# A change to a kernel

A Trainium2 kernel in raw Bass. Each change is traced through the code before it is run; then its result is given, and at the end why.

## The inputs

From the reference program:

~~~python
kernel_name = 'mk_vit_tower_d1_tok_img512_r4_c966cf'
~~~

The reference program's inputs, by name, type and shape:

~~~text
x: float32 [64, 3, 224, 224]
L0_tok_W: float32 [128, 2352]
L0_tok_b: float32 [128]
L0_tok_class_token: float32 [1, 128]
L0_tok_pos_embed: float32 [65, 128]
L0_attn_Wq: float32 [128, 128]
L0_attn_bq: float32 [128]
L0_attn_Wk: float32 [128, 128]
L0_attn_bk: float32 [128]
L0_attn_Wv: float32 [128, 128]
L0_attn_bv: float32 [128]
L0_attn_Wo: float32 [128, 128]
L0_attn_bo: float32 [128]
L0_ffn_ln_scale: float32 [128]
L0_ffn_ln_bias: float32 [128]
L0_ffn_shared_in_w: float32 [512, 128]
L0_ffn_shared_out_w: float32 [128, 256]
L0_ffn_shared_out_b: float32 [128]
L0_ffn_expert_in_w: float32 [512, 128]
L0_ffn_expert_out_weight: float32 [8, 128, 256]
L0_ffn_expert_out_bias: float32 [8, 128]
L0_ffn_group_gate_w: float32 [2, 128]
L0_ffn_expert_gate_w: float32 [8, 128]
L0_ffn_group_bias: float32 [2]
L0_ffn_expert_bias: float32 [8]
~~~

## The kernel

This version passes the check below. Parts that the changes do not touch are left out, as marked.

~~~python
from contextlib import ExitStack
import numpy as np
import concourse.bass as bass
from concourse import mybir
F32 = mybir.dt.float32
F32R = mybir.dt.float32r
ALU = mybir.AluOpType
ACT = mybir.ActivationFunctionType
AX = mybir.AxisListType
IMAGES, CHANNELS, SIDE, GRID = 64, 3, 224, 8
PATCH = SIDE // GRID
NPATCH = GRID * GRID
SEQ = NPATCH + 1
D = 128
IN_D = CHANNELS * PATCH * PATCH
NMAIN = IN_D // 128
NTAIL = IN_D - NMAIN * 128
GROUP_IMAGES = 8
GROUPS = IMAGES // GROUP_IMAGES
TOK = GROUP_IMAGES * NPATCH
TILES = TOK // 128
HEADS, DH = 8, 16
HP = HEADS // 2
H = 256
HC = H // 128
EXPERTS, EG = 8, 4
NGATE = 2 + EXPERTS
ATTN_EPS = 1e-6
LN_EPS = 1e-5
AHEAD = 6
PIECES = [(j, j + 3) for j in range(0, NMAIN, 3)]
C_ID, C_PAR, C_TRI, C_THR, C_HROW, C_HMASK, C_PMASK = 0, 128, 130, 146, 150, 158, 286
C_B2, C_HEAD, C_SLIDE = 302, 304, 312
NCONST = 312 + 2 * IMAGES - 2
V_POS, V_TOK_B, V_BK, V_BV, V_SCALE, V_BIAS = NCONST, NCONST + 64, NCONST + 65, NCONST + 66, NCONST + 67, NCONST + 68
NCOLS = NCONST + 69
# ... lines 37 to 51 left out
class Event:
    def __init__(self, ctx, nc, name, per=1):
        self.sem = ctx.enter_context(nc.semaphore(name))
        self.per = per
def need(engine, event, g, k=None):
    value = event.per * g + (event.per if k is None else k)
    if isinstance(value, int) and value <= 0:
        return
    engine.wait_ge(event.sem, value)
def vit_tower(nc, A, out):
    ctx = ExitStack()
    with ctx:
        def sb(name, shape, dt=F32):
            return ctx.enter_context(nc.sbuf_tensor(name, shape, dt))
        def ps(name, shape):
            return ctx.enter_context(nc.psum_tensor(name, shape, F32))
        def ev(name, per=1):
            return Event(ctx, nc, name, per)
# ... lines 70 to 77 left out
        w_sout = sb("w_sout", [128, HC, D])
        w_eout_lo = sb("w_eout_lo", [128, HC, EXPERTS, D], F32R)
        w_eout_hi = sb("w_eout_hi", [128, HC, EXPERTS, D], F32R)
        out_bias = sb("out_bias", [EXPERTS + 1, D])
        w_attn = sb("w_attn", [128, 4, D])
        wq, wk, wv, wo = (w_attn[:, i, :] for i in range(4))
        ident = const[:, C_ID:C_ID + 128]
# ... lines 85 to 96 left out
        hn_t = sb("hn_t", [128, TOK])
# ... lines 98 to 143 left out
        count_t = sb("count_t", [EXPERTS + 1, TOK])
        silu = [sb(f"silu{i}", [128, TOK]) for i in range(2)]
        hidden = sb("hidden", [128, HC, TOK])
# ... lines 147 to 187 left out
        scores = ps("scores", [128, 2, 512])
        B0 = ps("B0", [128, 512])
        B1 = ps("B1", [128, 512])
        O = ps("O", [128, 512])
        C0 = ps("C0", [128, 512])
        C1 = ps("C1", [128, 512])
        w_piece = [ev(f"w_piece{i}", 0) for i in range(len(PIECES))]
# ... lines 195 to 209 left out
        exp_done, psum_done = ev("exp_done", 2 * TILES), ev("psum_done", TILES)
        sum_done, rec_done = ev("sum_done", 2), ev("rec_done", 2)
        pt_full, pt_done, pv_full = ev("pt_full", TILES), ev("pt_done", TILES), ev("pv_full", TILES)
        pcls_done, acls_done = ev("pcls_done", 2), ev("acls_done", 4)
        o1_done, attn_done = ev("o1_done", 4), ev("attn_done", 8)
        ot_full, ot_done, y_full = ev("ot_full"), ev("ot_done"), ev("y_full")
        hbo_done, h2_done = ev("hbo_done"), ev("h2_done")
        bn2_done, mv2_step = ev("bn2_done", TILES), ev("mv2_step", 6)
        var2_done, rstd2_done = ev("var2_done"), ev("rstd2_done")
        z_done, zt_full, zt_done = ev("z_done", TILES), ev("zt_full"), ev("zt_done", 2)
        zlo_done = ev("zlo_done")
        hhi_done, hlo_done = ev("hhi_done", HC), ev("hlo_done", HC)
        whi_done, wlo_done = ev("whi_done", 0), ev("wlo_done", 0)
        g_full, shift_done, rexp_done = ev("g_full"), ev("shift_done"), ev("rexp_done")
        route_step, comb_done, count_done = ev("route_step", 17), ev("comb_done"), ev("count_done")
        cnt_full, cnt_done = ev("cnt_full"), ev("cnt_done")
        ina_full, inb_full = ev("ina_full", 4), ev("inb_full", 4)
        silu_done, hid_done = ev("silu_done", 4), ev("hid_done", 4)
        sh_full, ysh_done = ev("sh_full"), ev("ysh_done")
        e_full, prod_done = ev("e_full", 2 * TILES), ev("prod_done", 2 * TILES)
        tree1_done, tree2_done, tree_done = ev("tree1_done", TILES), ev("tree2_done", TILES), ev("tree_done", TILES)
        yout_done = ev("yout_done")
        table_done = ev("table_done", 2)
        pool_init = ev("pool_init", 0)
        hcls_step, cpow_step = ev("hcls_step", 0), ev("cpow_step", 0)
        cpe, cact, cdve = ev("cpe", 0), ev("cact", 0), ev("cdve", 0)
        tpe, tact, tdve, tpool = ev("tpe", 0), ev("tact", 0), ev("tdve", 0), ev("tpool", 0)
        POOL_INIT = 4
        first_loads = [(w_patch_tail[:, :], A["w_patch_tail"]), (const[:, :], A["const"])]
        row_loads = [(hidden[:, 0, :], A["rows"].to_broadcast([128, 4 * D])), (w_attn[:, :, :], A["w_attn"]),
                     (bq_row[:, :], A["bq_row"].to_broadcast([128, D]))]
        ffn_loads = [(w_in_raw[0][:, :], A["w_in"][:, 0]), (w_in_raw[1][:, :], A["w_in"][:, 1]),
                     (w_eout_raw[0][:, :, :], A["w_eout"][:, 0].rearrange("p (a e) d -> p a (e d)", e=EG)),
                     (w_eout_raw[1][:, :, :], A["w_eout"][:, 1].rearrange("p (a e) d -> p a (e d)", e=EG)),
                     (w_gate[:, :], A["w_gate"]), (gate_b[:, :], A["gate_b"].to_broadcast([128, NGATE])),
                     (w_sout[:, :, :], A["w_sout"]), (out_bias[:, :], A["out_bias"])]
        FIRST, ROW, FFN = 16 * len(first_loads), 16 * len(row_loads), 16 * len(ffn_loads)
        def groups(engine, body):
            body(0, 0)
            body(1, 1)
            with engine.Fori(2, GROUPS - 3, 2) as g:
                body(g, 0)
                body(g + 1, 1)
            body(GROUPS - 2, 0)
            body(GROUPS - 1, 1)
        def has_next(g):
            return not (isinstance(g, int) and g == GROUPS - 1)
        def has_last(g):
            return not (isinstance(g, int) and g == 0)
        def out_rows(g, b2):
            rows = out.rearrange("(g t b) n d -> g b n t d", t=TILES, b=2)
            return rows[bass.ds(g, 1), b2, 1:SEQ, :, :].rearrange("g n t d -> (g n) t d")
        def prob_bank(p):
            return (B0, B1, B0, B0)[p]
        def is_class(g):
            return isinstance(g, int) and g == GROUPS
        def ffn_banks(g, k):
            if is_class(g):
                bank = (O, acc)[k % 2]
                return bank[:, 0:64], bank[:, 64:128]
            return (C0, C1) if k % 2 == 0 else (scores[:, 0, :], scores[:, 1, :])
        def is_int(g, value):
            return isinstance(g, int) and g == value
        def z_bank(g):
            return C0 if is_int(g, 0) else B1
        def gate_bank(g):
            return B0 if is_class(g) else C1
        def count_bank(g):
            return B0[:, 128:256] if is_class(g) else B1
        def shared_bank(g):
            return B0[:, 256:384] if is_class(g) else C0
        def expert_bank(u):
            return (C1, scores[:, 0, :], scores[:, 1, :], C0)[u % 4]
        block = ctx.enter_context(nc.Block())
        @block.sync
        def _(sp):
            def load_x(g):
                for i, (a, b) in enumerate(PIECES):
                    need(sp, x_used, g - 1, i + 1)
                    src = A["x_main"][bass.ds(g, 1), :, a:b, :].rearrange("g p j t -> (g p) j t")
                    sp.dma_start(x_main[:, a:b, :], src).then_inc(x_in[i].sem, 16)
                need(sp, acc_full, g - 1)
                src = A["x_tail"][bass.ds(g, 1), :, :].rearrange("g p t -> (g p) t")
                sp.dma_start(x_tail[:, :], src).then_inc(x_in[-1].sem, 16)
            def store(g):
                need(sp, yout_done, g)
                for b2 in range(2):
                    sp.dma_start(out_rows(g, b2), y_out[64 * b2:64 * b2 + 64, :].rearrange("n (t d) -> n t d", d=D))\
                        .then_inc(stored.sem, 16)
            load_x(0)
            load_x(1)
            for dst, src in ffn_loads:
                sp.dma_start(dst, src).then_inc(w_ffn.sem, 16)
            load_x(2)
            load_x(3)
            with sp.Fori(4, GROUPS) as g:
                store(g - 4)
                load_x(g)
            for g in range(GROUPS - 4, GROUPS):
                store(g)
            need(sp, yout_done, GROUPS)
            sp.dma_start(out[:, 0, :], y_cls[0:IMAGES, 0:D]).then_inc(stored.sem, 16)
            sp.wait_ge(stored.sem, 32 * GROUPS + 16)
        @block.tensor
        def _(pe):
            mm = nc.tensor.matmul
            def transposes(dst, tiles, rows=128):
                for t, src in enumerate(tiles):
                    last = nc.tensor.transpose(dst[0:rows, t * 128:(t + 1) * 128], src, ident)
                return last
            def patch(g, j0, j1):
                if j0 == 0:
                    need(pe, hT_done, g - 1)
                for j in range(j0, j1):
                    for i, (a, _) in enumerate(PIECES):
                        if j == a:
                            need(pe, x_in[i], g)
                            if isinstance(g, int) and g == 0:
                                pe.wait_ge(w_piece[i].sem, 16)
                    if j < NMAIN:
                        last = mm(acc[:, :], w_patch[:, j, :], x_main[:, j, :], start=(j == 0), stop=False)
                        if any(j == b - 1 for _, b in PIECES):
                            last.then_inc(x_used.sem, 1)
                    else:
                        need(pe, x_in[-1], g)
                        mm(acc[:, :], w_patch_tail[:, :], x_tail[:, :], start=False, stop=True)\
                            .then_inc(acc_full.sem, 1)
            def to_natural(g):
                need(pe, hT_done, g)
                if not (isinstance(g, int) and g <= 1):
                    need(pe, hid_done, g - 2)
                transposes(C1, [h_t[:, t * 128:(t + 1) * 128] for t in range(TILES)]).then_inc(nat_full.sem, 1)
            def normed_t(g):
                need(pe, hn_done, g)
                need(pe, ot_done, g - 1)
                transposes(B1, [hn_nat[:, t * 128:(t + 1) * 128] for t in range(TILES)]).then_inc(hnt_full.sem, 1)
            def k_proj(g):
                need(pe, hnt_done, g)
                if not is_int(g, 1):
                    need(pe, zt_done, g - 1)
                mm(B1[:, :], wk[:, :], hn_t[:, :], start=True, stop=True).then_inc(k_full.sem, 1)
            def q_proj(g):
                need(pe, h2_done, g - 1)
                for t in range(TILES):
                    last = mm(B0[:, t * D:(t + 1) * D], hn_t[:, t * 128:(t + 1) * 128], wq[:, :], start=True, stop=True)
                last.then_inc(q_full.sem, 1)
            def k_sums(g):
                need(pe, kt_done, g)
                need(pe, o1_done, g - 1)
                for t in range(TILES):
                    last = mm(O[:, t * 16:(t + 1) * 16], k_t[:, t * 128:(t + 1) * 128], k_sel[:, :], start=True, stop=True)
                last.then_inc(ks_full.sem, 1)
            def v_proj(g):
                need(pe, qraw_done, g)
                for t in range(TILES):
                    last = mm(B0[:, t * D:(t + 1) * D], hn_t[:, t * 128:(t + 1) * 128], wv[:, :], start=True, stop=True)
                last.then_inc(v_full.sem, 1)
            def q_transpose(g):
                need(pe, qn_done, g)
                need(pe, kbd_done, g)
                transposes(B1, [q_nat[:, t * 128:(t + 1) * 128] for t in range(TILES)]).then_inc(qt_full.sem, 1)
# ... lines 371 to 382 left out
            def prob_transpose(g, p):
                need(pe, exp_done, g, 2 * p + 2)
                dst = prob_bank(p)
                if p == 0:
                    need(pe, v_done, g)
                elif p == 1:
                    need(pe, q_done, g)
                else:
                    need(pe, pt_done, g, (1, 3)[p - 2])
                transposes(dst, [probs[p % 2][:, hp, :] for hp in range(HP)]).then_inc(pt_full.sem, 1)
            def prob_v(g, p):
                need(pe, pt_done, g, p + 1)
                if p == 0:
                    need(pe, v_done, g)
                    need(pe, cscore_done, g)
                elif p == 2:
                    need(pe, o1_done, g, 2)
                for hp in range(HP):
                    c = (p % 2) * 256 + hp * 64
                    pair = v_bd[:, bass.ds(g * TILES + p, 1), hp, :, :].rearrange("p a b c -> p (a b c)")
                    last = mm(O[:, c:c + 64], probs_t[p % 2][:, hp * 128:(hp + 1) * 128], pair, start=True, stop=True)
                last.then_inc(pv_full.sem, 1)
            def attn_transpose(g):
                need(pe, attn_done, g)
                need(pe, pt_done, g, 2)
                if has_last(g):
                    need(pe, cnt_done, g - 1)
                transposes(B1, [attn_nat[:, t].rearrange("p h e d -> p (h e d)") for t in range(TILES)])\
                    .then_inc(ot_full.sem, 1)
            def out_proj(g):
                need(pe, ot_done, g)
                need(pe, pt_done, g)
                for t in range(TILES):
                    last = mm(B0[:, t * D:(t + 1) * D], attn_t[:, t * 128:(t + 1) * 128], wo[:, :],
                              start=True, stop=True)
                last.then_inc(y_full.sem, 1)
            def z_transpose(g):
                need(pe, z_done, g)
                if has_next(g):
                    need(pe, hnt_done, g + 1)
                transposes(z_bank(g), [z_nat[:, t * 128:(t + 1) * 128] for t in range(TILES)]).then_inc(zt_full.sem, 1)
            def gates(g, tiles, rows):
                need(pe, zt_done, g)
                if not is_class(g):
                    need(pe, prod_done, g - 1, 5)
                for t in range(tiles):
                    last = mm(gate_bank(g)[0:rows, t * NGATE:(t + 1) * NGATE], z_t[:, t * 128:t * 128 + rows], w_gate[:, :],
                              start=True, stop=True)
                last.then_inc(g_full.sem, 1)
            def ffn_in(g, k, n):
                net, c = k // 2, k % 2
                a_bank, b_bank = ffn_banks(g, k)
                if is_class(g) and k < 2:
                    pass
                elif k == 0:
                    need(pe, route_step, g, 2)
                    need(pe, prod_done, g - 1)
                elif k == 1:
                    need(pe, sub_done, g)
                else:
                    need(pe, hid_done, g, k - 1)
                need(pe, zlo_done, g)
                for bank, first, full in ((a_bank, c * 128, ina_full), (b_bank, H + c * 128, inb_full)):
                    cols = slice(first, first + 128)
                    mm(bank[:, 0:n], w_in_hi[:, net, cols], z_hi[:, 0:n], start=True, stop=False)
                    mm(bank[:, 0:n], w_in_hi[:, net, cols], z_lo[:, 0:n], start=False, stop=False)
                    mm(bank[:, 0:n], w_in_lo[:, net, cols], z_hi[:, 0:n], start=False, stop=True)\
                        .then_inc(full.sem, 1)
            def counts(g, tiles, rows):
                need(pe, count_done, g)
                if isinstance(g, int) and g == GROUPS - 1:
                    need(pe, zt_done, g)
                elif not is_class(g):
                    need(pe, pt_done, g + 1, 2)
                else:
                    need(pe, route_step, g, 2)
                for t in range(tiles):
                    last = nc.tensor.transpose(count_bank(g)[0:EXPERTS + 1, t * 128:t * 128 + rows], count[0:rows, t, :],
                                               ident[0:rows, 0:rows])
                last.then_inc(cnt_full.sem, 1)
            def shared_out(g, t, rows, final):
                if t == 0:
                    need(pe, hid_done, g)
                    need(pe, cnt_done, g)
                cols = slice(t * 128, t * 128 + rows)
                dst = shared_bank(g)[0:rows, t * D:(t + 1) * D]
                for c in range(HC):
                    mm(dst, hidden[:, c, cols], w_sout[:, c, :], start=(c == 0), stop=False)
                last = mm(dst, count_t[:, cols], out_bias[:, :], start=False, stop=True)
                if final:
                    last.then_inc(sh_full.sem, 1)
            def expert(g, u, rows):
                t, half = u // 2, u % 2
                if u == 0:
                    need(pe, hlo_done, g)
                    if not (isinstance(g, int) and g >= GROUPS - 2):
                        need(pe, nat_done, g + 2)
                elif u == 1 and not (isinstance(g, int) and g >= GROUPS - 1):
                    need(pe, sub_done, g + 1)
                elif u == 3:
                    need(pe, ysh_done, g)
                elif u >= 4:
                    need(pe, prod_done, g, u - 3)
                if isinstance(g, int) and g == GROUPS:
                    need(pe, prod_done, g - 1)
                dst = expert_bank(u)
                cols = slice(t * 128, t * 128 + rows)
                for c in range(HC):
                    w_hi, w_lo = (w[:, c, half * EG:(half + 1) * EG, :].rearrange("p e d -> p (e d)")
                                  for w in (w_eout_hi, w_eout_lo))
                    h_hi, h_lo = hidden_hi[:, c, cols], hidden_lo[:, c, cols]
                    mm(dst[0:rows, :], h_hi, w_hi, start=(c == 0), stop=False)
                    mm(dst[0:rows, :], h_hi, w_lo, start=False, stop=False)
                    last = mm(dst[0:rows, :], h_lo, w_hi, start=False, stop=(c == HC - 1))
                last.then_inc(e_full.sem, 1)
            def class_scores():
                need(pe, cscore_done, GROUPS - 1)
                need(pe, hT_done, GROUPS - 1)
                for half in range(2):
                    last = nc.tensor.transpose(acc[:, half * 128:(half + 1) * 128],
                                               cls_scores[:, half * 128:(half + 1) * 128], ident)
                last.then_inc(tpe.sem, 1)
            def class_probs():
                pe.wait_ge(tdve.sem, 11)
                for half in range(2):
                    last = nc.tensor.transpose(acc[:, 256 + half * 128:256 + (half + 1) * 128],
                                               tc_prob[:, 2 * half:2 * half + 2, :].rearrange("p b m -> p (b m)"), ident)
                last.then_inc(tpe.sem, 1)
            def class_values(half):
                if half == 0:
                    pe.wait_ge(tact.sem, 3)
                    mm(acc[0:IMAGES, 0:D], tc_pcc_bd[:, :, :, :].rearrange("p a b c -> p (a b c)"), v_cls_rows[:, :],
                       start=True, stop=False)
                pe.wait_ge(tdve.sem, 12 + half)
                pe.wait_ge(tpool.sem, 1 + half)
                for pair in range(16 * half, 16 * half + 16):
                    first = C_SLIDE + IMAGES - 2 - 2 * pair
                    last = mm(acc[0:IMAGES, 0:D], const[:, first:first + IMAGES], tc_pv[:, pair, :],
                              start=False, stop=(pair == IMAGES // 2 - 1))
                if half:
                    last.then_inc(tpe.sem, 1)
            def class_attn_t():
                pe.wait_ge(tact.sem, 4)
                nc.tensor.transpose(acc[:, 256:256 + IMAGES], tc_attn[:, :], ident[0:IMAGES, 0:IMAGES])\
                    .then_inc(tpe.sem, 1)
            def class_out():
                pe.wait_ge(tact.sem, 5)
                mm(acc[0:IMAGES, 128:256], tc_attn_t[:, :], wo[:, :], start=True, stop=True).then_inc(tpe.sem, 1)
            patch(0, 0, 12)
            pe.wait_ge(w_first.sem, FIRST)
            pe.wait_ge(w_row.sem, ROW)
            pe.wait_ge(hcls_step.sem, 4)
            nc.tensor.transpose(B1[:, 0:128], hn_cls[:, :], ident).then_inc(cpe.sem, 1)
            patch(0, 12, 14)
            pe.wait_ge(cact.sem, 1)
            mm(O[:, 0:128], hn_cls_t[:, :], wq[:, :], start=True, stop=True)
            mm(O[:, 128:256], hn_cls_t[:, :], wk[:, :], start=True, stop=True)
            mm(O[:, 256:384], hn_cls_t[:, :], wv[:, :], start=True, stop=True)
            mm(O[:, 384:512], bv_col[:, 0:1].to_broadcast([128, 128]), wo[:, :], start=True, stop=True)\
                .then_inc(cpe.sem, 1)
            patch(0, 14, 17)
            pe.wait_ge(cdve.sem, 9)
            nc.tensor.transpose(C0[:, 0:128], k_cls[:, :], ident)
            nc.tensor.transpose(C0[:, 128:256], qn_cls[:, :], ident).then_inc(cpe.sem, 1)
            patch(0, 17, NMAIN + 1)
            to_natural(0)
            patch(1, 0, AHEAD)
            normed_t(0)
            def body(g, par):
                nxt, last = has_next(g), has_last(g)
                ahead = 0 if last else AHEAD
                def fill(j0, j1):
                    if nxt and j1 > ahead:
                        patch(g + 1, max(j0, ahead), j1)
                k_proj(g)
                if last and not is_int(g, 1):
                    gates(g - 1, TILES, 128)
                q_proj(g)
# ... lines 561 to 567 left out
                if last:
                    ffn_in(g - 1, 0, TOK)
                    ffn_in(g - 1, 1, TOK)
                if not nxt:
                    class_scores()
                q_transpose(g)
# ... lines 574 to 584 left out
                score(g, 2)
                fill(6, 9)
                prob_transpose(g, 1)
                fill(9, 10)
                if not nxt:
                    expert(g - 1, 0, 128)
                prob_v(g, 1)
                if not nxt:
                    class_probs()
                score(g, 3)
                fill(10, 13)
                if not nxt:
                    counts(g - 1, TILES, 128)
                prob_transpose(g, 2)
                if nxt and last:
                    counts(g - 1, TILES, 128)
                fill(13, 14)
                if not nxt:
                    shared_out(g - 1, 0, 128, False)
                    shared_out(g - 1, 1, 128, False)
                    shared_out(g - 1, 2, 128, False)
                prob_v(g, 2)
                fill(14, 18)
                prob_transpose(g, 3)
                fill(18, NMAIN + 1)
                if nxt and last:
                    shared_out(g - 1, 0, 128, False)
                    shared_out(g - 1, 1, 128, False)
                elif not nxt:
                    shared_out(g - 1, 3, 128, True)
                    expert(g - 1, 1, 128)
                prob_v(g, 3)
                if nxt:
                    to_natural(g + 1)
                if nxt and last:
                    shared_out(g - 1, 2, 128, False)
                    shared_out(g - 1, 3, 128, True)
                    expert(g - 1, 0, 128)
                elif not nxt:
                    expert(g - 1, 2, 128)
                attn_transpose(g)
                if nxt and last:
                    expert(g - 1, 1, 128)
                out_proj(g)
                if nxt and last:
                    expert(g - 1, 2, 128)
                if nxt:
                    normed_t(g + 1)
                if last:
                    expert(g - 1, 3, 128)
                if last:
                    expert(g - 1, 4, 128)
                if nxt and last:
                    expert(g - 1, 5, 128)
                if last:
                    z_transpose(g)
                if not nxt:
                    class_values(0)
                    expert(g - 1, 5, 128)
                if last:
                    expert(g - 1, 6, 128)
                if not nxt:
                    class_values(1)
                if last:
                    expert(g - 1, 7, 128)
                if not nxt:
                    class_attn_t()
            pe.wait_ge(cdve.sem, 19)
            groups(pe, body)
            L = GROUPS - 1
            gates(L, TILES, 128)
            class_out()
            for k in range(4):
                ffn_in(L, k, TOK)
            counts(L, TILES, 128)
            for t in range(TILES):
                shared_out(L, t, 128, t == TILES - 1)
            need(pe, z_done, GROUPS, 1)
            nc.tensor.transpose(B1[:, 0:IMAGES], z_nat[0:IMAGES, 0:128], ident[0:IMAGES, 0:IMAGES])\
                .then_inc(zt_full.sem, 1)
            expert(L, 0, 128)
            gates(GROUPS, 1, IMAGES)
            for u in range(1, 4):
                expert(L, u, 128)
            ffn_in(GROUPS, 0, IMAGES)
            ffn_in(GROUPS, 1, IMAGES)
            expert(L, 4, 128)
            expert(L, 5, 128)
            ffn_in(GROUPS, 2, IMAGES)
            ffn_in(GROUPS, 3, IMAGES)
            counts(GROUPS, 1, IMAGES)
            expert(L, 6, 128)
            expert(L, 7, 128)
            shared_out(GROUPS, 0, IMAGES, True)
            expert(GROUPS, 0, IMAGES)
            expert(GROUPS, 1, IMAGES)
        @block.scalar
        def _(act):
            def go(dst, src, func=ACT.Copy, **kw):
                return nc.scalar.activation(dst, src, func, **kw)
            def load_table(g, k, func):
                need(act, table_done, g, k)
                go(table_row[:, :], const[:, 0:1], func).then_inc(table_done.sem, 1)
            def natural(g, par):
                need(act, nat_full, g)
                need(act, h2_done, g - 2)
                go(h_nat[par][:, :], C1[:, :]).then_inc(nat_done.sem, 1)
            def normed_t(g):
                need(act, hnt_full, g)
                go(hn_t[:, :], B1[:, :]).then_inc(hnt_done.sem, 1)
            def k_plain(g):
                need(act, k_full, g)
                go(k_t[:, :], B1[:, :], ACT.Relu, bias=bk_col[:, 0:1]).then_inc(kt_done.sem, 1)
            def q_masked(g):
                need(act, qt_full, g)
                for e in range(2):
                    go(q_mask[:, :, e, :], B1[:, :].rearrange("p (b n) -> p b n", n=NPATCH),
                       scale=const[:, C_PAR + e:C_PAR + e + 1]).then_inc(q_done.sem, 1)
            def v_blocks(g):
                need(act, v_full, g)
                for b2 in range(2):
                    r = slice(64 * b2, 64 * b2 + 64)
                    go(v_bd[r, bass.ds(g * TILES, TILES), :, b2, :], B0[r, :].rearrange("p (a h c) -> p a h c", h=HP, c=32))\
                        .then_inc(v_done.sem, 1)
            def k_blocks(g):
                need(act, k_full, g)
                for hp in range(HP):
                    r = slice(32 * hp, 32 * hp + 32)
                    go(k_bd[r, :, hp, 0:NPATCH], B1[r, :].rearrange("p (b m) -> p b m", m=NPATCH), ACT.Relu,
                       bias=bk_col[r, 0:1])\
                        .then_inc(kbd_done.sem, 1)
            def exps(g, p):
                need(act, sub_done, g, p + 1)
                need(act, pt_full, *((g, p - 1) if p >= 2 else (g - 1, p + 3)))
                need(act, psum_done, *((g, p - 1) if p >= 2 else (g - 1, p + 3)))
                need(act, pcls_done, g - 1, p // 2 + 1)
                go(probs[p % 2][:, :, :].rearrange("p h (b m) -> p h b m", b=2),
                   shift[p % 2][:, :, :, 0:NPATCH].rearrange("p b h m -> p h b m"), ACT.Exp).then_inc(exp_done.sem, 1)
                go(exp_cls[:, p], shift[p % 2][:, :, :, NPATCH].rearrange("p b h -> p h b"), ACT.Exp)\
                    .then_inc(exp_done.sem, 1)
            def probs_out(g, p):
                need(act, pt_full, g, p + 1)
                if p >= 2:
                    need(act, pv_full, g, p - 1)
                go(probs_t[p % 2][:, :], prob_bank(p)[:, :]).then_inc(pt_done.sem, 1)
            def attn_out(g):
                need(act, ot_full, g)
                go(attn_t[:, :], B1[:, :]).then_inc(ot_done.sem, 1)
            def z_out(g, n):
                need(act, zt_full, g)
                need(act, inb_full, g - 1)
                for dst in (z_hi, z_t):
                    go(dst[:, 0:n], z_bank(g)[:, 0:n], ACT.Identity, scale=ln_scale[:, 0:1], bias=ln_bias[:, 0:1])\
                        .then_inc(zt_done.sem, 1)
            def hidden_high(g, c, n):
                need(act, hid_done, g, HC + c + 1)
                if is_class(g):
                    need(act, e_full, g - 1, 2)
                go(hidden_hi[:, c, 0:n], silu[c][:, 0:n]).then_inc(hhi_done.sem, 1)
            def route_exp(g, tiles, rows):
                need(act, shift_done, g)
                go(e_exp[0:rows, 0:2 * tiles, :], e_shift[0:rows, 0:2 * tiles, :], ACT.Exp).then_inc(rexp_done.sem, 1)
            def silus(g, k, n):
                need(act, inb_full if is_class(g) else ina_full, g, k + 1)
                if k >= 2:
                    need(act, hid_done, g, k - 1)
                else:
                    need(act, hlo_done, g - 1, k + 1)
                go(silu[k % 2][:, 0:n], ffn_banks(g, k)[0][:, 0:n], ACT.Silu).then_inc(silu_done.sem, 1)
            def counts_out(g, n):
                need(act, cnt_full, g)
                go(count_t[:, 0:n], count_bank(g)[0:EXPERTS + 1, 0:n]).then_inc(cnt_done.sem, 1)
            for i, (a, b) in enumerate(PIECES):
                act.dma_start(w_patch[:, a:b, :], A["w_patch"][:, a:b, :]).then_inc(w_piece[i].sem, 16)
                if i == 1:
                    for dst, src in first_loads:
                        act.dma_start(dst, src).then_inc(w_first.sem, 16)
                elif i == 3:
                    for dst, src in row_loads:
                        act.dma_start(dst, src).then_inc(w_row.sem, 16)
            act.wait_ge(cpe.sem, 1)
            go(hn_cls_t[:, :], B1[:, 0:128]).then_inc(cact.sem, 1)
            act.wait_ge(cpe.sem, 3)
            go(k_cls_t[:, :], C0[:, 0:1]).then_inc(cact.sem, 1)
            go(qn_cls_t[:, :], C0[:, 128:129]).then_inc(cact.sem, 1)
            act.wait_ge(pool_init.sem, POOL_INIT)
            act.wait_ge(cact.sem, 3)
            for hp in range(HP):
                r = slice(32 * hp, 32 * hp + 32)
                go(k_bd[r, :, hp, NPATCH:SEQ], k_cls_t[r, 0:1].unsqueeze(2).to_broadcast([32, GROUP_IMAGES, 1]))\
                    .then_inc(cact.sem, 1)
            natural(0, 0)
            normed_t(0)
            def body(g, par):
                nxt, last = has_next(g), has_last(g)
                load_table(g, 0, ACT.Silu if last else ACT.Relu)
                k_plain(g)
                k_blocks(g)
# ... lines 783 to 797 left out
                probs_out(g, 0)
                if not nxt:
                    act.wait_ge(tdve.sem, 4)
                    go(tc_exp[:, :, :], tc_shift[:, :, :], ACT.Exp).then_inc(tact.sem, 1)
                    go(tc_cc_exp[:, :], tc_cc[:, :], ACT.Exp).then_inc(tact.sem, 1)
                if last:
                    hidden_high(g - 1, 1, TOK)
                    route_exp(g - 1, TILES, 128)
                else:
                    act.wait_ge(w_ffn.sem, FFN)
                    for i in range(2):
                        go(w_in_hi[:, i], w_in_raw[i][:, :]).then_inc(whi_done.sem, 1)
                exps(g, 2)
                probs_out(g, 1)
                if not nxt:
                    act.wait_ge(tpe.sem, 2)
                    go(tc_prob_t[:, :], acc[:, 256:512]).then_inc(tact.sem, 1)
                    counts_out(g - 1, TOK)
                exps(g, 3)
                probs_out(g, 2)
                if nxt and last:
                    counts_out(g - 1, TOK)
                probs_out(g, 3)
                if nxt:
                    natural(g + 1, 1 - par)
                attn_out(g)
                if nxt:
                    normed_t(g + 1)
                if last:
                    z_out(g, TOK)
                    if not nxt:
                        act.wait_ge(tpe.sem, 3)
                        go(tc_attn[:, :], acc[0:IMAGES, 0:D]).then_inc(tact.sem, 1)
                        act.wait_ge(tpe.sem, 4)
                        go(tc_attn_t[:, :], acc[:, 256:256 + IMAGES]).then_inc(tact.sem, 1)
                else:
                    for c in range(HC):
                        go(w_eout_hi[:, c].rearrange("p e d -> p (e d)"), w_eout_raw[c].rearrange("p a b -> p (a b)"))\
                            .then_inc(whi_done.sem, 1)
            groups(act, body)
            L = GROUPS - 1
            load_table(L, 2, ACT.Silu)
            for k in range(4):
                silus(L, k, TOK)
            load_table(L, 3, ACT.Exp)
            counts_out(L, TOK)
            hidden_high(L, 0, TOK)
            hidden_high(L, 1, TOK)
            route_exp(L, TILES, 128)
            z_out(GROUPS, IMAGES)
            route_exp(GROUPS, 1, IMAGES)
            load_table(L, 4, ACT.Silu)
            for k in range(4):
                silus(GROUPS, k, IMAGES)
            hidden_high(GROUPS, 0, IMAGES)
            hidden_high(GROUPS, 1, IMAGES)
            counts_out(GROUPS, IMAGES)
        @block.vector
        def _(dve):
            v = nc.vector
            def bcast(ap, n):
                return ap.unsqueeze(len(ap.shape)).to_broadcast(list(ap.shape) + [n])
            def moments(src, stats, m, var, scale, offset, bn_done, step, var_done, g, tiles, rows):
                r, T = slice(0, rows), slice(0, tiles)
                for t in range(tiles):
                    v.bn_stats(stats[r, t, :], src[r, t * 128:(t + 1) * 128]).then_inc(bn_done.sem, 1)
                need(dve, bn_done, g, tiles)
                v.tensor_tensor(m[r, 1, T], stats[r, T, 1], stats[r, T, 4], ALU.add).then_inc(step.sem, 1)
                v.tensor_tensor(m[r, 2, T], stats[r, T, 1], stats[r, T, 4], ALU.subtract).then_inc(step.sem, 1)
                v.tensor_tensor(m[r, 3, T], stats[r, T, 2], stats[r, T, 5], ALU.add).then_inc(step.sem, 1)
                need(dve, step, g, 2)
                v.tensor_scalar(m[r, 0, T], m[r, 1, T], 0.5, None, ALU.mult).then_inc(step.sem, 1)
                v.scalar_tensor_tensor(m[r, 4, T], m[r, 2, T], D / 4.0, m[r, 2, T], ALU.mult, ALU.mult)\
                    .then_inc(step.sem, 1)
                need(dve, step, g, 5)
                v.tensor_tensor(m[r, 5, T], m[r, 3, T], m[r, 4, T], ALU.add).then_inc(step.sem, 1)
                need(dve, step, g, 6)
                v.tensor_scalar(var[r, T], m[r, 5, T], scale / D, offset, ALU.mult, ALU.add).then_inc(var_done.sem, 1)
            def normalise(dst, src, mv, rstd, done, tiles, rows):
                for t in range(tiles):
                    v.tensor_scalar(dst[0:rows, t * 128:(t + 1) * 128], src[0:rows, t * 128:(t + 1) * 128],
                                    mv[0:rows, 0, t:t + 1], rstd[0:rows, t:t + 1], ALU.subtract, ALU.mult)\
                        .then_inc(done.sem, 1)
            def tokens(g):
                need(dve, acc_full, g)
                v.scalar_tensor_tensor(h_t[:, :].rearrange("p (b n) -> p b n", n=NPATCH),
                                       acc[:, :].rearrange("p (b n) -> p b n", n=NPATCH), tok_b[:, 0:1],
                                       pos_t[:, :].unsqueeze(1).to_broadcast([128, GROUP_IMAGES, NPATCH]),
                                       ALU.add, ALU.mult).then_inc(hT_done.sem, 1)
            def norm1(g, par):
                need(dve, nat_done, g)
                moments(h_nat[par], stats1, mv1, var1, 1.0, LN_EPS, bn1_done, mv1_step, var1_done, g, TILES, 128)
            def norm1_scale(g, par):
                need(dve, rstd1_done, g)
                normalise(hn_nat, h_nat[par], mv1, rstd1, hn_done, TILES, 128)
            def q_add(g):
                need(dve, q_full, g)
                need(dve, qt_full, g - 1)
                v.tensor_tensor(q_nat[:, :].rearrange("p (t d) -> p t d", d=D),
                                B0[:, :].rearrange("p (t d) -> p t d", d=D),
                                bq_row[:, :].unsqueeze(1).to_broadcast([128, TILES, D]), ALU.add)\
                    .then_inc(qraw_done.sem, 1)
# ... lines 900 to 913 left out
            def row_maxes(g, p):
                need(dve, s_full, g, p + 1)
                s = scores[:, :, 0:HP * SEQ].rearrange("p b (h m) -> p b h m", m=SEQ)
                v.tensor_reduce(row_max[p % 2][:, :, :], s, AX.X, ALU.max).then_inc(max_done.sem, 1)
                need(dve, max_done, g, p + 1)
                need(dve, exp_done, *((g, 2 * (p - 1)) if p >= 2 else (g - 1, 2 * (p + 3))))
                v.tensor_tensor(shift[p % 2][:, :, :, :], s, bcast(row_max[p % 2][:, :, :], SEQ), ALU.subtract)\
                    .then_inc(sub_done.sem, 1)
            def row_sums(g, p):
# ... lines 923 to 925 left out
                if p % 2:
                    half = p // 2
                    pair = slice(2 * half, 2 * half + 2)
                    need(dve, psum_done, g, p + 1)
                    v.tensor_tensor(row_sum[:, pair], patch_sum[:, pair], exp_cls[:, pair], ALU.add)\
# ... lines 931 to 935 left out
            def attn_scale(g, half):
                need(dve, pv_full, g, 2 * half + 2)
                need(dve, rec_done, g, half + 1)
                o = O[:, :].rearrange("p (a b e d) -> p a b e d", a=8, b=2, e=2)
                for e in range(2):
                    r = slice(64 * e, 64 * e + 64)
                    rec = row_rec[r, 2 * half:2 * half + 2].rearrange("p a h b -> p (a h) b")
                    v.tensor_tensor(attn_patch[half][r], o[r, :, :, e, :], bcast(rec, DH), ALU.mult)\
                        .then_inc(o1_done.sem, 1)
# ... lines 945 to 956 left out
            def residual(g, par):
                need(dve, y_full, g)
                need(dve, hbo_done, g)
                v.tensor_tensor(h2[par][:, :], B0[:, :], h_nat[par][:, :], ALU.add).then_inc(h2_done.sem, 1)
            def norm2(g, src, tiles, rows):
                need(dve, h2_done, g)
                moments(src, stats2, mv2, var2, 1.0 + LN_EPS, LN_EPS * LN_EPS, bn2_done, mv2_step, var2_done, g, tiles,
                        rows)
            def norm2_scale(g, src, tiles, rows):
                need(dve, rstd2_done, g)
                normalise(z_nat, src, mv2, rstd2, z_done, tiles, rows)
            def logits(g, tiles, rows):
                r, T, S = slice(0, rows), tiles, 2 * tiles
                gates_ps = gate_bank(g)[r, 0:T * NGATE].rearrange("p (t n) -> p t n", n=NGATE)
                gb = gate_b[r, :].unsqueeze(1).to_broadcast([rows, T, NGATE])
                need(dve, g_full, g)
                v.tensor_tensor(g_logit[r, 0:T], gates_ps[:, :, 0:2], gb[:, :, 0:2], ALU.add).then_inc(route_step.sem, 1)
                v.tensor_tensor(e_logit[r, 0:S].rearrange("p (t a) e -> p t (a e)", a=2), gates_ps[:, :, 2:NGATE],
                                gb[:, :, 2:NGATE], ALU.add).then_inc(route_step.sem, 1)
            def choose(g, tiles, rows):
                def chained(ins):
                    nonlocal n
                    ins.then_inc(route_step.sem, 1)
                    n += 1
                    need(dve, route_step, g, n)
# ... lines 982 to 1005 left out
                def chained(ins):
                    nonlocal n
                    ins.then_inc(route_step.sem, 1)
                    n += 1
                    need(dve, route_step, g, n)
# ... lines 1011 to 1027 left out
            def hidden_mul(g, k, n):
                net, c = k // 2, k % 2
                need(dve, silu_done, g, k + 1)
                need(dve, inb_full, g, k + 1)
                dst = silu[c] if net else hidden[:, c]
                v.tensor_tensor(dst[:, 0:n], silu[k % 2][:, 0:n], ffn_banks(g, k)[1][:, 0:n], ALU.mult)\
                    .then_inc(hid_done.sem, 1)
            def shared_add(g, src, tiles, rows):
                need(dve, sh_full, g)
                if not is_class(g):
                    need(dve, stored, g - 1)
                dst = y_cls if is_class(g) else y_out
                v.tensor_tensor(dst[0:rows, 0:tiles * D], shared_bank(g)[0:rows, 0:tiles * D],
                                src[0:rows, 0:tiles * D], ALU.add).then_inc(ysh_done.sem, 1)
# ... lines 1042 to 1055 left out
            def output(g, tiles, rows):
                need(dve, ysh_done, g)
                need(dve, tree_done, g, tiles)
                y = y_cls if is_class(g) else y_out
                v.tensor_tensor(y[0:rows, 0:tiles * D], y[0:rows, 0:tiles * D],
                                (routed_cls if is_class(g) else routed)[0:rows, 0:tiles].rearrange("p t d -> p (t d)"), ALU.add).then_inc(yout_done.sem, 1)
            dve.wait_ge(w_first.sem, FIRST)
            dve.wait_ge(w_row.sem, ROW)
# ... lines 1064 to 1114 left out
            def class_max():
                dve.wait_ge(tpe.sem, 1)
                s = acc[:, 0:256].rearrange("p (a m) -> p a m", m=NPATCH)
                v.tensor_reduce(tc_max0[:, :], s, AX.X, ALU.max).then_inc(tdve.sem, 1)
                dve.wait_ge(tdve.sem, 1)
                v.tensor_scalar(tc_max[:, :], tc_max0[:, :], cc_col[:, 0:1], None, ALU.max).then_inc(tdve.sem, 1)
                dve.wait_ge(tdve.sem, 2)
                v.tensor_tensor(tc_shift[:, :, :], s, bcast(tc_max[:, :], NPATCH), ALU.subtract)\
                    .then_inc(tdve.sem, 1)
                v.tensor_scalar(tc_cc[:, :], tc_max[:, :], -1.0, cc_col[:, 0:1], ALU.mult, ALU.add)\
                    .then_inc(tdve.sem, 1)
# ... lines 1126 to 1141 left out
            def class_weigh(half):
                dve.wait_ge(tact.sem, 3)
                pairs = slice(16 * half, 16 * half + 16)
                v.tensor_tensor(tc_pv[0:64, pairs, :].rearrange("p a (h e d) -> p (a h) e d", e=2, d=DH),
                                v_bd[0:64, pairs, :, 0, :].rearrange("p a h (e d) -> p (a h) e d", e=2),
                                bcast(tc_prob_t[0:64, 128 * half:128 * half + 128]
                                      .rearrange("p (a e) -> p a e", e=2), DH), ALU.mult).then_inc(tdve.sem, 1)
# ... lines 1149 to 1207 left out
            L = GROUPS - 1
# ... lines 1209 to 1243 left out
        def _(pool):
            q = nc.gpsimd
            def norm_scale1(g):
                need(pool, var1_done, g)
                q.tensor_tensor(rstd1[:, :], var1[:, :], neg_half[:, :], ALU.pow).then_inc(rstd1_done.sem, 1)
            def norm_scale2(g, tiles, rows):
                need(pool, var2_done, g)
                q.tensor_tensor(rstd2[0:rows, 0:tiles], var2[0:rows, 0:tiles], neg_half[0:rows, 0:tiles], ALU.pow)\
                    .then_inc(rstd2_done.sem, 1)
            def bias_residual(g, par):
                need(pool, nat_done, g)
                need(pool, hn_done, g)
                q.tensor_tensor(h_nat[par][:, :].rearrange("p (t d) -> p t d", d=D),
                                h_nat[par][:, :].rearrange("p (t d) -> p t d", d=D),
                                bo2[:, :].unsqueeze(1).to_broadcast([128, TILES, D]), ALU.add).then_inc(hbo_done.sem, 1)
# ... lines 1259 to 1270 left out
            def class_weigh(half):
                need(pool, acls_done, GROUPS - 1)
                if half:
                    need(pool, rstd2_done, GROUPS - 1)
                pool.wait_ge(tact.sem, 3)
                pairs = slice(16 * half, 16 * half + 16)
                q.tensor_tensor(tc_pv[64:128, pairs, :].rearrange("p a (h e d) -> p (a h) e d", e=2, d=DH),
                                v_bd[64:128, pairs, :, 1, :].rearrange("p a h (e d) -> p (a h) e d", e=2),
                                tc_prob_t[64:128, 128 * half:128 * half + 128].rearrange("p (a e) -> p a e", e=2)
                                .unsqueeze(3).to_broadcast([64, 64, 2, DH]), ALU.mult).then_inc(tpool.sem, 1)
                pool.wait_ge(tpool.sem, half + 1)
# ... lines 1282 to 1292 left out
            def z_low(g, n):
                need(pool, zt_done, g)
                need(pool, inb_full, g - 1)
                q.tensor_tensor(z_lo[:, 0:n], z_t[:, 0:n], z_hi[:, 0:n].bitcast(F32), ALU.subtract)\
                    .then_inc(zlo_done.sem, 1)
            def hidden_low(g, c, n):
                need(pool, hhi_done, g, c + 1)
                q.tensor_tensor(hidden_lo[:, c, 0:n], silu[c][:, 0:n],
                                hidden_hi[:, c, 0:n].bitcast(F32), ALU.subtract).then_inc(hlo_done.sem, 1)
# ... lines 1302 to 1348 left out
            L = GROUPS - 1
# ... lines 1350 to 1360 left out
OUT_SHAPE = (IMAGES, SEQ, D)
def kernel(x, L0_tok_W, L0_tok_b, L0_tok_class_token, L0_tok_pos_embed, L0_attn_Wq, L0_attn_bq, L0_attn_Wk,
# ... lines 1363 to 1373 left out
    def t(a):
        return np.asarray(a).T
    def col(a):
        return np.asarray(a).reshape(-1, 1)
    def row(a):
        return np.asarray(a).reshape(1, -1)
# ... lines 1380 to 1399 left out
    for name, a in layouts.items():
        a = np.ascontiguousarray(a)
        arrays[f"in_{name}"] = a
        A[name] = nc.dram_tensor(f"in_{name}", a.shape, mybir.dt.from_np(a.dtype), kind="ExternalInput").ap()
    out = nc.dram_tensor("out_tokens", OUT_SHAPE, F32, kind="ExternalOutput").ap()
# ... lines 1405 to 1408 left out
~~~

## The check

Each version is built for the chip and then run in the instruction-level simulator with its race detector on. The run must end, and the outputs must be finite and agree with the reference within bounds. A version can fail by a data race, a semaphore race, a deadlock, NaN or inf, wrong values, a read of memory that it has not written, or a refusal by the build. The simulator fills memory that was never written with NaN and refuses most reads of bytes that still belong to an earlier tile.

## Change 1, to the kernel above

~~~diff
--- before.py
+++ after.py
@@ -225,6 +225,7 @@
         cnt_full, cnt_done = ev("cnt_full"), ev("cnt_done")
         ina_full, inb_full = ev("ina_full", 4), ev("inb_full", 4)
         silu_done, hid_done = ev("silu_done", 4), ev("hid_done", 4)
+        sht_full, sht_done = ev("sht_full"), ev("sht_done")
         sh_full, ysh_done = ev("sh_full"), ev("ysh_done")
         e_full, prod_done = ev("e_full", 2 * TILES), ev("prod_done", 2 * TILES)
         tree1_done, tree2_done, tree_done = ev("tree1_done", TILES), ev("tree2_done", TILES), ev("tree_done", TILES)
@@ -277,7 +278,10 @@
         def count_bank(g):
             return B0[:, 128:256] if is_class(g) else B1
         def shared_bank(g):
+            return B0[:, 384:512] if is_class(g) else C0
+        def shared_t_bank(g):
             return B0[:, 256:384] if is_class(g) else C0
+        ysh_t = hn_t
         def expert_bank(u):
             return (C1, scores[:, 0, :], scores[:, 1, :], C0)[u % 4]
         block = ctx.enter_context(nc.Block())
@@ -460,17 +464,21 @@
                     last = nc.tensor.transpose(count_bank(g)[0:EXPERTS + 1, t * 128:t * 128 + rows], count[0:rows, t, :],
                                                ident[0:rows, 0:rows])
                 last.then_inc(cnt_full.sem, 1)
-            def shared_out(g, t, rows, final):
-                if t == 0:
+            def shared_t(g, n, parts=(0, 1)):
+                dst = shared_t_bank(g)[:, 0:n]
+                if 0 in parts:
                     need(pe, hid_done, g)
+                    mm(dst, w_sout[:, 0, :], hidden[:, 0, 0:n], start=True, stop=False)
+                if 1 in parts:
                     need(pe, cnt_done, g)
-                cols = slice(t * 128, t * 128 + rows)
-                dst = shared_bank(g)[0:rows, t * D:(t + 1) * D]
-                for c in range(HC):
-                    mm(dst, hidden[:, c, cols], w_sout[:, c, :], start=(c == 0), stop=False)
-                last = mm(dst, count_t[:, cols], out_bias[:, :], start=False, stop=True)
-                if final:
-                    last.then_inc(sh_full.sem, 1)
+                    mm(dst, w_sout[:, 1, :], hidden[:, 1, 0:n], start=False, stop=False)
+                    mm(dst, out_bias[:, :], count_t[:, 0:n], start=False, stop=True).then_inc(sht_full.sem, 1)
+            def shared_natural(g, tiles, rows):
+                need(pe, sht_done, g)
+                for t in range(tiles):
+                    last = nc.tensor.transpose(shared_bank(g)[0:rows, t * D:(t + 1) * D], ysh_t[:, t * 128:t * 128 + rows],
+                                               ident)
+                last.then_inc(sh_full.sem, 1)
             def expert(g, u, rows):
                 t, half = u // 2, u % 2
                 if u == 0:
@@ -600,26 +608,23 @@
                     counts(g - 1, TILES, 128)
                 fill(13, 14)
                 if not nxt:
-                    shared_out(g - 1, 0, 128, False)
-                    shared_out(g - 1, 1, 128, False)
-                    shared_out(g - 1, 2, 128, False)
+                    shared_t(g - 1, TOK)
                 prob_v(g, 2)
                 fill(14, 18)
                 prob_transpose(g, 3)
                 fill(18, NMAIN + 1)
                 if nxt and last:
-                    shared_out(g - 1, 0, 128, False)
-                    shared_out(g - 1, 1, 128, False)
+                    shared_t(g - 1, TOK, (0,))
                 elif not nxt:
-                    shared_out(g - 1, 3, 128, True)
+                    shared_natural(g - 1, TILES, 128)
                     expert(g - 1, 1, 128)
                 prob_v(g, 3)
                 if nxt:
                     to_natural(g + 1)
                 if nxt and last:
-                    shared_out(g - 1, 2, 128, False)
-                    shared_out(g - 1, 3, 128, True)
+                    shared_t(g - 1, TOK, (1,))
                     expert(g - 1, 0, 128)
+                    shared_natural(g - 1, TILES, 128)
                 elif not nxt:
                     expert(g - 1, 2, 128)
                 attn_transpose(g)
@@ -657,13 +662,13 @@
             for k in range(4):
                 ffn_in(L, k, TOK)
             counts(L, TILES, 128)
-            for t in range(TILES):
-                shared_out(L, t, 128, t == TILES - 1)
+            shared_t(L, TOK)
             need(pe, z_done, GROUPS, 1)
             nc.tensor.transpose(B1[:, 0:IMAGES], z_nat[0:IMAGES, 0:128], ident[0:IMAGES, 0:IMAGES])\
                 .then_inc(zt_full.sem, 1)
             expert(L, 0, 128)
             gates(GROUPS, 1, IMAGES)
+            shared_natural(L, TILES, 128)
             for u in range(1, 4):
                 expert(L, u, 128)
             ffn_in(GROUPS, 0, IMAGES)
@@ -674,8 +679,9 @@
             ffn_in(GROUPS, 3, IMAGES)
             counts(GROUPS, 1, IMAGES)
             expert(L, 6, 128)
+            shared_t(GROUPS, IMAGES)
             expert(L, 7, 128)
-            shared_out(GROUPS, 0, IMAGES, True)
+            shared_natural(GROUPS, 1, IMAGES)
             expert(GROUPS, 0, IMAGES)
             expert(GROUPS, 1, IMAGES)
         @block.scalar
@@ -754,6 +760,11 @@
             def counts_out(g, n):
                 need(act, cnt_full, g)
                 go(count_t[:, 0:n], count_bank(g)[0:EXPERTS + 1, 0:n]).then_inc(cnt_done.sem, 1)
+            def shared_out(g, n):
+                need(act, sht_full, g)
+                if is_class(g):
+                    need(act, sh_full, g - 1)
+                go(ysh_t[:, 0:n], shared_t_bank(g)[:, 0:n]).then_inc(sht_done.sem, 1)
             for i, (a, b) in enumerate(PIECES):
                 act.dma_start(w_patch[:, a:b, :], A["w_patch"][:, a:b, :]).then_inc(w_piece[i].sem, 16)
                 if i == 1:
@@ -817,9 +828,13 @@
                 probs_out(g, 2)
                 if nxt and last:
                     counts_out(g - 1, TOK)
+                elif not nxt:
+                    shared_out(g - 1, TOK)
                 probs_out(g, 3)
                 if nxt:
                     natural(g + 1, 1 - par)
+                if nxt and last:
+                    shared_out(g - 1, TOK)
                 attn_out(g)
                 if nxt:
                     normed_t(g + 1)
@@ -844,6 +859,7 @@
             hidden_high(L, 0, TOK)
             hidden_high(L, 1, TOK)
             route_exp(L, TILES, 128)
+            shared_out(L, TOK)
             z_out(GROUPS, IMAGES)
             route_exp(GROUPS, 1, IMAGES)
             load_table(L, 4, ACT.Silu)
@@ -852,6 +868,7 @@
             hidden_high(GROUPS, 0, IMAGES)
             hidden_high(GROUPS, 1, IMAGES)
             counts_out(GROUPS, IMAGES)
+            shared_out(GROUPS, IMAGES)
         @block.vector
         def _(dve):
             v = nc.vector
~~~

### Trace

1. Diff, in order.
 - New events `sht_full`, `sht_done`, per 1, so two more semaphores.
 - `shared_bank` for the class group moves to `B0[:, 384:512]`. `shared_t_bank` is `B0[:, 256:384]` for the class and `C0` otherwise. `ysh_t` aliases `hn_t`.
 - PE: `shared_out` becomes `shared_t` (two parts, transposed product) plus `shared_natural` (transposes back).
 - PE body: part 0 before `prob_v(g, 3)`, part 1 after `to_natural`, `shared_natural` after `expert(g - 1, 0, 128)`. The last trip has its own placement.
 - PE tail: `shared_t(L, TOK)`, later `shared_natural(L, ...)` after `gates(GROUPS, ...)`. For the class, `shared_t` sits between experts 6 and 7.
 - ACT: `shared_out` copies PSUM to `ysh_t`, placed in the body and twice in the tail.

2. Shapes. `w_sout[:, c, :]` is [128, 128] and stationary, and `hidden[:, c, 0:n]` is [128, 512] and moving, so the output is [128, 512] fp32, 2 KiB, one bank. `out_bias` [9, 128] with `count_t[:, 0:n]` [9, n] gives [128, n]. The return transpose takes [128, rows] and yields [rows, 128]; with rows 64 it fills `B0[0:64, 384:512]`, and `shared_add` reads `[0:64, 0:128]` of that slice. Layout and values agree with the removed form.

3. Does splitting the accumulation corrupt it? On middle trips part 0 has `start=True` on C0, then `prob_v(g, 3)` writes O and `to_natural(g + 1)` writes C1, then part 1 adds in C0. The Trainium skill's PSUM page limits a first matmul's clearing to the bank that it writes, so C0's bits stay set. Nothing on PE writes C0 between the parts.

4. Is `hn_t` still wanted when ACT overwrites it? At g=1, `shared_out(0)` waits `sht_full` at 1, raised by PE after `k_proj(1)` and `q_proj(1)`. `v_proj(1)` was also over: `prob_transpose` p 0 does `need(pe, v_done, g)`, and ACT itself waits `v_full`. The next writer, `normed_t(2)` on ACT, waits `hnt_full` for 2, which PE raises after `shared_natural(0)`. Matmuls complete in program order, so the alias is ordered.

5. Is C0 free on middle trips? Part 0 waits `need(pe, hid_done, g)`, all four products, and each `hidden_mul` waits its `silu_done`, so ACT has left C0 from `ffn_in` k=2. `shared_natural` waits `sht_done`, so ACT has left before PE rewrites C0. `expert` u=3 waits `ysh_done` before reusing C0.

6. Can PE and ACT block each other at g=2..6? PE: `to_natural(g+1)`, part 1, expert 0, `shared_natural`. ACT: `counts_out(g-1)`, `probs_out(g, 3)`, `natural(g+1)`, `shared_out(g-1)`, `attn_out`. Expert 0 wants `nat_done` for g+1, given by `natural` ahead of `shared_out`. `shared_out` wants `sht_full`, raised before expert 0. `attn_out` wants `ot_full`, raised later. No cycle appears in these two queues.

7. Trip g=7. PE: `counts(6)`, `prob_transpose(2)`, `shared_t(6)`, `prob_v(2)`, `prob_transpose(3)`, `shared_natural(6)`. ACT: `counts_out(6)`, `exps(3)`, `probs_out(2)`, `shared_out(6)`, `probs_out(3)`. `prob_transpose(3)` needs `pt_done` at 3, from `probs_out(2)`; `shared_natural` needs `sht_done`, met by a ready `sht_full`. It flows.

8. Tail for L=7. ACT reaches `shared_out(L)` after `route_exp(L)`. PE reaches `shared_natural(L)` only after `z_done` of GROUPS, expert 0 and `gates(GROUPS)`. `sh_full` for L now comes after the class `z_done`, where it formerly came before. If DVE issued `shared_add(L)` ahead of the class normalisation, PE and DVE would block. That DVE tail is left out, so this cannot be decided from the printed lines.

9. Class banks. `B0` holds gates in columns 0:10, counts in 128:192, the new transposed sum in 256:320 and the natural sum in 384:512, all in one physical bank. The removed code did, at t == 0, `need(pe, hid_done, g)` and `need(pe, cnt_done, g)` before any matmul. The new code does `need(pe, hid_done, g)`, then `mm(dst, w_sout[:, 0, :], hidden[:, 0, 0:n], start=True, stop=False)`, and only then `need(pe, cnt_done, g)`. Who else is in B0 then?

10. ACT's `counts_out(GROUPS)` reads `B0[0:9, 128:192]`, partitions of quadrant 0. It follows `hidden_high(GROUPS, 1)`, which itself waits `hid_done` at 4 for the class. PE's part 0 writes `B0[0:128, 256:320]`, quadrant 0 included, once the same `hid_done` count is reached. Does anything else order them? Between `counts(GROUPS)` and `shared_t(GROUPS)` PE has only `expert(L, 6)`, waiting `prod_done` of L at 3, which no printed line ties to `cnt_done`. `hid_done` comes from `hidden_mul`, which waits `silu_done` and `inb_full`, both before the counts copy. So the ACT read and the PE write are unordered, and both are released by about the same event: ACT has one 64-column copy to do first, then the counts read.

11. Do disjoint columns save it? The skill's PSUM page says a TensorE write and a ScalarE read of one bank and quadrant collide even at disjoint columns. The kernel keeps that rule here too: `silus` waits `inb_full` rather than `ina_full` for the class, because both halves share a bank, and `counts` for the class waits `route_step` 2 although gates occupy other columns.

12. The same order for L is harmless: counts lie in B1 and the sum in C0. On g=7 likewise. `shared_natural(GROUPS)` waits `sht_done`, which follows `counts_out` on ACT, so it is ordered. The copy into `ysh_t` for the class waits `sh_full` of L, closing the reuse of `hn_t`.

13. Weighing. The body placement, the alias and the shapes hold. The fault that the printed lines establish is the class `shared_t` matmul into B0 without the `cnt_done` wait that formerly preceded it, against the ACT read of the same bank. The DVE tail order leaves a smaller chance of a hang. The forecast is a data race by PSUM bank conflict.

Verdict before the run: it fails with a data race (chance of passing: 22 in 100).

### Result

The version failed with a data race.

~~~text
PsumBankConflict: PSUM bank conflict (core 0): Activation READ(B0) and the earlier PE WRITE(B0) both use PSUM bank 3, partitions 0-31, and nothing orders them: the earlier instruction is PE instruction #1532 and engine Activation is only synchronized with PE instructions through #1525.
Prior Instruction I-2129 :  PE Matmult wait:S[hid_done]>=36 out=[dt.float32@B0_set+256:[[512, 128], [1, 64]]] in=[dt.float32@hidden_set:[[1024, 128], [1, 64]], dt.float32@w_sout_set:[[256, 128], [1, 128]]] start_tensor_calc=True stop_tensor_calc=False tile_size=(128, 128) tile_position=(0, 0) 
Current Instruction I-2809 : ACT Activation wait:S[cnt_full]>=9 out=[dt.float32@count_t_set:[[512, 9], [1, 64]]] in=[dt.float32@B0_set+128:[[512, 9], [1, 64]], 0, 1, 0] func=ActivationFunctionType.Copy  update:S[cnt_done]++1
~~~

## Trying a fix

Step 10 found this fault: in `shared_t(GROUPS, IMAGES)`, PE's `B0` write at column 256 waits only `hid_done` at 36, unordered with ACT's `count_t` copy from column 128, bank 3, partitions 0-31. The class needs `cnt_done` before part 0; other groups count in `B1`.

~~~diff
--- before.py
+++ after.py
@@ -469,4 +469,6 @@
                 if 0 in parts:
                     need(pe, hid_done, g)
+                    if is_class(g):
+                        need(pe, cnt_done, g)
                     mm(dst, w_sout[:, 0, :], hidden[:, 0, 0:n], start=True, stop=False)
                 if 1 in parts:
~~~

The class part 0 now starts only after ACT's copy has finished, so the two accesses to `B0` are ordered. `counts(GROUPS, 1, IMAGES)` precedes the new wait on PE, and `counts_out` needs nothing later from PE, so no cycle forms. The failed run already reached the class counts, beyond the tail that step 8 doubted. What remains is a hidden conflict at the final class transposes or in left-out DVE lines; that risk is small. Chance of passing: 92 in 100.

The patched version passed the check.

The pass confirms that `need(pe, cnt_done, g)` ahead of part 0 orders the class write after ACT's copy; the patched version was not run on a chip. It cures the fault and keeps the whole change. It gives up the overlap of the class part 0 with that copy. The same wait placed before `shared_t(GROUPS, IMAGES)` in the PE tail would order them too. The run also completes the tail that step 8 doubted.

## Why change 1 failed

The deciding rule is bank by quadrant. The Trainium skill's PSUM page gives it: a TensorE write and a ScalarE read there collide even at disjoint columns. Before the change `shared_out` took both waits at `t == 0`, ahead of any matmul, which protected these lines. A chip would be exposed to error 1004 and wrong data whenever the two overlap (not run).

The trace in hindsight. The forecast of a data race by PSUM bank conflict was right. Steps 9 and 10 decided it and hold, and step 11 supplied the rule. Step 8 rested on the left-out DVE tail and said so. The patched version keeps `shared_natural(L, TILES, 128)` after `gates(GROUPS, 1, IMAGES)`, so that order does not hang in the simulator. The split accumulation of step 3 and the `hn_t` alias of step 4 also stand in the patched version.

To carry over. When a matmul group is split so that a wait moves from before its first matmul to between its parts, check whether the first part writes a PSUM bank and quadrant that another engine may still be reading or writing, with only that wait to order the two, even at other columns.
